# A change to a kernel

A Trainium2 kernel in raw Bass. Each change is traced through the code before it is run; then its result is given, and at the end why.

## The inputs

From the reference program:

~~~python
kernel_name = 'mk_hybrid_d2_jaxref_r8_7d5246'
~~~

The reference program's inputs, by name, type and shape:

~~~text
L0_attn_a_x: float32 [1, 1024, 256]
L0_attn_a_Wq: float32 [256, 256]
L0_attn_a_Wk: float32 [256, 256]
L0_attn_a_Wv: float32 [256, 256]
L0_attn_a_Wo: float32 [256, 256]
L0_attn_b_w_in: float32 [1024, 256]
L0_attn_b_w_out: float32 [256, 512]
L0_attn_b_conv_w: float32 [512, 1, 4]
L0_attn_b_conv_b: float32 [512]
L0_attn_b_D: float32 [512]
L0_ffn_w12: float32 [8, 256, 256]
L0_ffn_w3: float32 [8, 256, 128]
L0_ffn_router_w: float32 [8, 256]
L0_ffn_expert_bias: float32 [8]
L0_ffn_sw1: float32 [1024, 256]
L0_ffn_sw2: float32 [1024, 256]
L0_ffn_sw3: float32 [256, 1024]
L1_attn_a_A_log: float32 [256, 16]
L1_attn_a_D: float32 [256]
L1_attn_a_x_proj_w: float32 [160, 256]
L1_attn_a_dt_proj_w: float32 [256, 128]
L1_attn_a_dt_proj_b: float32 [256]
L1_attn_b_Wq: float32 [256, 4096]
L1_attn_b_Wk: float32 [256, 512]
L1_attn_b_Wv: float32 [256, 512]
L1_attn_b_Wo: float32 [4096, 256]
L1_attn_b_q_norm_w: float32 [128]
L1_attn_b_k_norm_w: float32 [128]
L1_ffn_gate_w: float32 [16, 256]
L1_ffn_wg: float32 [16, 256, 128]
L1_ffn_wu: float32 [16, 256, 128]
L1_ffn_wd: float32 [16, 128, 256]
~~~

## The kernel

This version passes the check below. Parts that the changes do not touch are left out, as marked.

~~~python
from contextlib import ExitStack
import concourse.bass as bass
from concourse import mybir
F32 = mybir.dt.float32
F32R = mybir.dt.float32r
BF16 = mybir.dt.bfloat16
U32 = mybir.dt.uint32
I32 = mybir.dt.int32
ALU = mybir.AluOpType
ACT = mybir.ActivationFunctionType
AX = mybir.AxisListType.X
P = 128
T, D = 1024, 256
NT = T // P
DC = D // P
HALF = 512
# ... lines 17 to 22 stand in the diff
        self.eng, self.sem, self.n = eng, sem, 0
    def then(self, ins):
        self.n += 1
        ins.then_inc(self.sem, 1)
        self.eng.wait_ge(self.sem, self.n)
class Sems:
    def __init__(self, nc, tag):
        self.nc, self.tag, self.all = nc, tag, []
    def __enter__(self):
        return self
    def __call__(self, name):
        self.all.append(self.nc.alloc_semaphore(f"{self.tag}_{name}"))
# ... lines 35 to 38 left out
class Core:
    def __init__(self, nc, ctx):
        def sb(name, shape, dt=F32):
            return ctx.enter_context(nc.sbuf_tensor(name, shape, dt))
        self.nc = nc
        self.x = sb("stream", [P, NT, D])
        self.xnT = sb("xnT", [P, DC, T])
        self.xnT_high = sb("xnT_high", [P, DC, T], F32R)
        self.xnT_low = sb("xnT_low", [P, DC, T], F32R)
        self.ident = sb("ident", [P, P])
        self.zeros = sb("zeros", [P, HALF], BF16)
        self.minus_half = sb("minus_half", [P, NT])
        self.acc = ctx.enter_context(nc.psum_tensor("acc", [P, 4, HALF], F32))
        self.aux = ctx.enter_context(nc.psum_tensor("aux", [P, 4, HALF], F32))
def start(i):
    return isinstance(i, int) and i == 0
def pipeline(eng, steps, stages, body, done=0, lead=None):
# ... lines 56 to 69 left out
def three(w_high, w_low, x_high, x_low):
    return ((w_high, x_high), (w_high, x_low), (w_low, x_high))
def constants(nc, core, x_dram):
    with ExitStack() as ctx:
        sem = ctx.enter_context(Sems(nc, "start"))
        x_in = sem("x_in")
        filled = sem("filled")
# ... lines 77 to 82 left out
        def _(pool):
            pool.memset(core.ident[:, :], 0.0).then_inc(filled, 1)
            pool.wait_ge(filled, 1)
            pool.affine_select(out=core.ident[:, :], in_=core.ident[:, :], compare_op=ALU.not_equal,
                               fill=1.0, base=0, pattern=[[-1, P]], channel_multiplier=1)
# ... lines 88 to 94 stand in the diff
        self.whole = whole
# ... lines 96 to 102 stand in the diff
        self.rstd_ready = sem("rstd_ready")
        self.xn_ready = sem("xn_ready")
        self.turned = sem("turned")
        self.xnT_ready = sem("xnT_ready")
        self.high_ready = sem("xnT_high_ready")
        self.low_ready = sem("xnT_low_ready")
    def vector(self, dve):
        c = self.core
        def statistics(q):
            for t in (2 * q, 2 * q + 1):
                dve.bn_stats(self.stats[:, t, :], c.x[:, t, :]).then_inc(self.stats_done, 1)
            for t in (2 * q, 2 * q + 1):
                dve.wait_ge(self.stats_done, t + 1)
                dve.bn_aggr(self.mv[:, t, :], self.stats[:, t, :]).then_inc(self.var_ready, 1)
# ... lines 117 to 123 stand in the diff
            pair = slice(2 * q * P, (2 * q + 2) * P)
            dve.tensor_tensor(c.xnT_low[:, :, pair], c.acc[:, q, :].rearrange("p (k t) -> p k t", k=DC),
                              c.xnT_high[:, :, pair].bitcast(F32), ALU.subtract).then_inc(self.low_ready, 1)
# ... lines 127 to 133 left out
    def gpsimd(self, pool):
        for q in range(NT // 2):
            two = slice(2 * q, 2 * q + 2)
            pool.wait_ge(self.var_ready, 2 * q + 2)
            pool.tensor_scalar(self.rstd[:, two], self.mv[:, two, 1], LN_EPS, None, ALU.add).then_inc(self.eps_added, 1)
# ... lines 139 to 150 left out
    def scalar(self, act):
        c = self.core
        for q in range(NT // 2):
            act.wait_ge(self.turned, q + 1)
            act.activation(c.xnT_high[:, :, 2 * q * P:(2 * q + 2) * P],
                           c.acc[:, q, :].rearrange("p (k t) -> p k t", k=DC), ACT.Copy).then_inc(self.high_ready, 1)
        for q in range(NT // 2 if self.whole else 0):
            act.wait_ge(self.low_ready, q + 1)
            act.activation(c.xnT[:, :, 2 * q * P:(2 * q + 2) * P],
                           c.acc[:, q, :].rearrange("p (k t) -> p k t", k=DC),
                           ACT.Copy).then_inc(self.xnT_ready, 1)
def ffn_layer(nc, core, tag, up_dram, down_dram, router_dram, bias_dram, slots_dram, y_dram, shared):
    routed = E - shared
    UP = DC * 2 * P
    SLOTS, HIDDEN = 4, 4
    STAGES = 6
# ... lines 167 to 177 stand in the diff
        steps = []
        def dense(i):
            steps.extend(("split", m) for m in splits.get(i, ()))
            steps.extend([("up", i), ("silu", i)])
            if i == 3:
                steps.extend([("round", 0), ("round", 1), ("round", 2)])
            elif i > 3 and i != FRONT:
# ... lines 185 to 194 stand in the diff
            if shared and s == 0:
# ... lines 196 to 211 stand in the diff
            sparse(s)
        dense(FRONT)
        sparse(TILES + 3)
# ... lines 215 to 228 stand in the diff
        if shared:
            w_high = sb("w_high", [P, SLOTS, UP + D], F32R)
            w_low = sb("w_low", [P, SLOTS, UP + D], F32R)
            silu_g = sb("silu_g", [P, 2, HALF])
            hidden = sb("hidden", [P, HIDDEN, HALF])
# ... lines 234 to 241 stand in the diff
        rank = sb("rank", [P, NT, routed])
        falling = sb("falling", [P, NT, routed])
        best = sb("best", [P, 2, NT, routed])
# ... lines 245 to 252 left out
        upto = sb("upto", [P, routed + 1])
        one_each = sb("one_each", [P, routed + 1])
        spot = sb("spot", [P, NT, routed])
# ... lines 256 to 274 stand in the diff
        shifted = sem("shifted")
        exp_ready = sem("exp_ready")
        mask_ready = sem("mask_ready")
# ... lines 278 to 287 stand in the diff
        w_low_by_pool = sem("w_low_by_pool")
        g_ready = sem("g_ready")
        u_ready = sem("u_ready")
# ... lines 291 to 293 left out
        low_ready = sem("low_ready")
        down_done = sem("down_done")
        xs_turned = sem("xs_turned")
# ... lines 297 to 301 left out
        y_ready = sem("y_ready")
        small = sem("small")
        added = sem("added")
        acc, aux = core.acc, core.aux
        def part_cols(s):
            return slice(0 if s < TILES else D, D + P if s >= 3 else D)
        def w_split(m):
            e = LOADS[m]
# ... lines 310 to 316 stand in the diff
        @block.sync
        def _(sp):
            sp.dma_start(w_router[:, :, :], router_dram).then_inc(router_in, 16)
            if bias_dram is not None:
                sp.dma_start(bias[:, :], bias_dram.rearrange("(a e) -> a e", a=1).to_broadcast([P, routed])).then_inc(router_in, 16)
            for m, e in enumerate(LOADS):
                if m >= STAGES:
                    sp.wait_ge(w_low_by_pool if by_pool[m - STAGES] else w_low_ready, low_count(m - STAGES))
                sp.dma_start(w[:, m % STAGES, 0:UP], up_dram[e:e + 1].rearrange("a p k n -> (a p) (k n)")).then_inc(w_in[m % STAGES], 16)
                sp.dma_start(w[:, m % STAGES, UP:], down_dram[e:e + 1].rearrange("a p n -> (a p) n")).then_inc(w_in[m % STAGES], 16)
            def load(s):
                sp.dma_start(xs[:, s % RING, :], slots_dram[s * P:(s + 1) * P, :]).then_inc(tile_in[s % RING], 16)
# ... lines 329 to 347 stand in the diff
            pool.memset(mask[:, NT:NT + 1, :], 0.0).then_inc(set_up, 1)
            pool.memset(one_each[:, :], 1.0).then_inc(set_up, 1)
            pool.memset(tiles[:, 0:1], 0.0).then_inc(set_up, 1)
            pool.iota(limits[:, :], [[P, LIMITS]], base=0, channel_multiplier=0,
# ... lines 352 to 358 stand in the diff
                if by_pool[m]:
                    split_high, split_low = w_split(m)
                    pool.wait_ge(w_high_ready, m + 1)
# ... lines 362 to 378 stand in the diff
                act.wait_ge(w_in[m % STAGES], 32 * (m // STAGES) + 32)
                if SLOTS <= LOADS[m] < shared:
                    act.wait_ge(down_done, 2 * (LOADS[m] - SLOTS) + 2)
                act.activation(w_split(m)[0], w[:, m % STAGES, :], ACT.Copy).then_inc(w_high_ready, 1)
            def silu(n):
                act.wait_ge(g_ready, n + 1)
                if n >= 2:
# ... lines 386 to 405 stand in the diff
                elif kind == "silu":
                    silu(n)
                elif kind == "share" and not shared:
                    act.wait_ge(shifted, 1)
                    act.activation(probs[:, :, :], select[:, :, :], ACT.Exp).then_inc(exp_ready, 1)
                elif kind == "round":
# ... lines 412 to 414 left out
                    act.activation(high[:, n % SLOTS], hidden[:, n % HIDDEN], ACT.Copy).then_inc(high_ready, 1)
                elif kind == "part":
                    cols = part_cols(n)
                    act.wait_ge(xs_turned, n + 1)
                    if n >= 3:
                        act.wait_ge(risen, n - 2)
                    act.activation(part_high[:, n % 3, cols], aux[:, n % 2, cols], ACT.Copy).then_inc(part_high_ready, 1)
                elif kind == "gate":
                    act.wait_ge(risen, n)
                    if n >= 4:
# ... lines 425 to 427 left out
                        act.activation(y_tile[:, m % 4, :], aux[:, 2 + n % 2, D:2 * D], ACT.Copy).then_inc(y_ready, 1)
# ... lines 429 to 433 left out
        def _(dve):
            def split(m):
                if not by_pool[m]:
                    split_high, split_low = w_split(m)
                    dve.wait_ge(w_high_ready, m + 1)
                    dve.tensor_tensor(split_low, w[:, m % STAGES, :], split_high.bitcast(F32),
                                      ALU.subtract).then_inc(w_low_ready, 1)
            def hide(n):
                dve.wait_ge(silu_ready, n + 1)
                dve.wait_ge(u_ready, n + 1)
                if n >= HIDDEN:
                    dve.wait_ge(low_ready, n - HIDDEN + 1)
# ... lines 446 to 456 stand in the diff
            def over(stat_ap):
                return stat_ap.unsqueeze(2).to_broadcast(wide)
            if shared:
                dve.wait_ge(exp_ready, 1)
                s.then(dve.tensor_scalar(select[:], select[:], 1.0, None, ALU.add))
                s.then(dve.reciprocal(probs[:], select[:]))
# ... lines 463 to 469 stand in the diff
                s.then(dve.tensor_tensor(rank[:], key, over((stat if j else top)[:]), ALU.is_equal))
                s.then(dve.tensor_tensor(rank[:], rank[:], falling[:], ALU.mult))
                s.then(dve.tensor_reduce(stat[:], rank[:], AX, ALU.max))
                s.then(dve.tensor_tensor(best[:, j], rank[:], over(stat[:]), ALU.is_equal))
# ... lines 474 to 484 stand in the diff
            dve.wait_ge(ranked, 1)
            few = [P, routed, LIMITS]
            s.then(dve.tensor_tensor(over_limit[:], count.unsqueeze(2).to_broadcast(few),
                                     limits[:].unsqueeze(1).to_broadcast(few), ALU.is_gt))
            s.then(dve.tensor_reduce(tiles[:, 1:], over_limit[:], AX, ALU.add))
            s.then(dve.tensor_tensor_scan(upto[:], one_each[:], tiles[:], 0.0, ALU.mult, ALU.add))
            s.then(dve.scalar_tensor_tensor(spot[:], upto[:, 0:routed].unsqueeze(1).to_broadcast(wide), float(P), before,
# ... lines 492 to 503 stand in the diff
                    s.then(dve.reciprocal(stat[:], stat[:]))
                    s.then(dve.tensor_tensor(probs[:], probs[:], over(stat[:]), ALU.mult))
                dve.wait_ge(index_ready, 1)
                s.then(dve.tensor_tensor(pick[:], best[:], probs[:].unsqueeze(1).to_broadcast(both), ALU.mult))
                s.then(dve.tensor_reduce(share[:], pick[:], AX, ALU.add))
                s.then(dve.tensor_tensor(stat[:], share[:, 0, :], share[:, 1, :], ALU.add))
# ... lines 510 to 515 stand in the diff
                elif kind == "hide":
                    hide(n)
                elif kind == "share":
                    shares()
                elif kind == "round":
                    dve.wait_ge(high_ready, n + 1)
                    dve.tensor_tensor(low[:, n % SLOTS], hidden[:, n % HIDDEN], high[:, n % SLOTS].bitcast(F32),
                                      ALU.subtract).then_inc(low_ready, 1)
                elif kind == "part":
                    cols = part_cols(n)
# ... lines 526 to 531 stand in the diff
                        dve.wait_ge(xs_turned, n)
                    dve.tensor_tensor(s_hidden[:, (n - 1) % 3, :], s_silu[:, n % 2, :], aux[:, 2 + n % 2, P:2 * P],
                                      ALU.mult).then_inc(s_hidden_ready, 1)
# ... lines 535 to 542 stand in the diff
                    dve.tensor_tensor(core.x[:, 2 * q:2 * q + 2, :], core.x[:, 2 * q:2 * q + 2, :],
                                      acc[:, q, :].rearrange("p (t d) -> p t d", t=2), ALU.add).then_inc(added, 1)
        @block.tensor
        def _(pe):
            expert = {}
            def choose():
                if len(expert) < TILES:
                    s = len(expert)
                    expert[s] = pe.value_load(tile_expert[0:1, s:s + 1], min_val=0, max_val=routed - 1)
            def up(n):
# ... lines 553 to 563 stand in the diff
                        pe.wait_ge(part_low_ready, TILES + 2 + g)
                    if n == FRONT + 1:
                        pe.wait_ge(y_ready, TILES - 1 + (1 - g))
                    for k in range(DC):
                        cols = slice(k * 2 * P + g * P, k * 2 * P + (g + 1) * P)
                        tokens = slice(n % 2 * HALF, (n % 2 + 1) * HALF)
# ... lines 570 to 579 stand in the diff
                pe.wait_ge(low_ready, n + 1)
                for t in range(NT // 2):
                    tile = n % 2 * (NT // 2) + t
# ... lines 583 to 587 left out
            def turn(s):
                if shared and s == 0:
                    pe.wait_ge(silu_ready, FRONT - 1)
                elif shared and s == 1:
                    pe.wait_ge(hidden_ready, FRONT - 1)
                elif s >= 2:
                    pe.wait_ge(part_low_ready, s - 1)
                if s < TILES:
                    pe.wait_ge(tile_in[s % RING], 16 * (s // RING) + 16)
# ... lines 597 to 601 left out
                last.then_inc(xs_turned, 1)
# ... lines 603 to 605 left out
            def rise(s):
                if s == 1:
# ... lines 608 to 620 stand in the diff
                    pe.wait_ge(y_ready, s - 5)
                pe.wait_ge(part_low_ready, s)
                r = (s - 1) % 3
                if s - 1 < TILES:
                    for k in range(DC):
                        rows = slice(k * P, (k + 1) * P)
# ... lines 627 to 629 left out
                if s >= 4:
                    for m, (a, b) in enumerate(three(part_high[:, r, D:], part_low[:, r, D:],
                                                     *sparse_weights(s - 4, slice(UP, UP + D)))):
                        last = pe.matmul(aux[:, 2 + s % 2, D:2 * D], a, b, start=m == 0, stop=m == 2)
# ... lines 634 to 647 stand in the diff
                up(1)
            pe.wait_ge(mask_ready, 1)
            pe.matmul(acc[:, 1, 0:(NT + 1) * routed], earlier[:, :], mask[:, :, :].rearrange("p t e -> p (t e)"),
# ... lines 651 to 656 left out
            if not shared:
                pe.wait_ge(experts_ready, 1)
# ... lines 659 to 665 stand in the diff
            for kind, n in steps:
                if kind == "up":
# ... lines 668 to 681 left out
def gqa_layer(nc, core, wq_dram, wkv_dram, wo_dram, norm_w_dram, cos_dram, sin_dram):
    with ExitStack() as ctx:
        def sb(name, shape, dt=F32):
            return ctx.enter_context(nc.sbuf_tensor(f"gqa_{name}", shape, dt))
        sem = ctx.enter_context(Sems(nc, "gqa"))
        norm = Norm(nc, core, ctx, sem, "gqa", whole=False)
# ... lines 688 to 765 left out
        acc, aux = core.acc, core.aux
# ... lines 767 to 771 left out
        def width(j):
# ... lines 773 to 777 left out
        def upto(value, total):
# ... lines 779 to 825 left out
        def _(pool):
# ... lines 827 to 831 left out
            pool.affine_select(out=below[:, :], in_=below[:, :], compare_op=ALU.is_ge, fill=-BIG,
                               base=0, pattern=[[-1, P]], channel_multiplier=1).then_inc(made, 1)
# ... lines 834 to 863 left out
        def _(act):
# ... lines 865 to 881 left out
            def split(i, j):
                if j % NT == 0:
                    h = 4 * i + j // NT
                    s = j // NT % 2
                    act.wait_ge(w_q_in[s], 16 * (2 * i + j // (2 * NT)) + 16)
                    if not (start(i) and j < 2 * NT):
                        act.wait_ge(projected, 2 * h - 2)
                    act.activation(w_q_high[:, s, :], w_q[:, s, :], ACT.Copy).then_inc(w_q_high_ready, 1)
# ... lines 890 to 1007 left out
            def split(i, j):
                if j % NT == 0:
                    s = j // NT % 2
                    dve.wait_ge(w_q_high_ready, 4 * i + j // NT + 1)
                    dve.tensor_tensor(w_q_low[:, s, :], w_q[:, s, :], w_q_high[:, s, :].bitcast(F32), ALU.subtract).then_inc(w_q_low_ready, 1)
# ... lines 1013 to 1153 left out
STACK = 3 * HD0
UNITS = 12
def masked_attention_layer(nc, core, wq_dram, wk_dram, wv_dram, wo_dram, slots_dram):
    SCALE = 1.0 / T ** 0.5
    HALVES = (0, 2, 1, 3)
    LOADS = 6
    LAG = 6
    RING = 6
# ... lines 1162 to 1167 left out
        steps, units = [], PAIRS * UNITS
# ... lines 1169 to 1193 left out
    steps = order()
    def places():
        place, before, had, left = {}, {}, [None] * 3, [0.0] * 3
        pe = dve = act = 0.0
        for kind, n in steps:
# ... lines 1199 to 1221 left out
    with ExitStack() as ctx:
        def sb(name, shape, dt=F32):
            return ctx.enter_context(nc.sbuf_tensor(f"mat_{name}", shape, dt))
        sem = ctx.enter_context(Sems(nc, "mat"))
        norm = Norm(nc, core, ctx, sem, "mat", whole=False)
# ... lines 1227 to 1231 left out
        after = sb("after", [P, P])
# ... lines 1233 to 1264 left out
        w_low_ready = sem("w_low_ready")
        wo_in = sem("wo_in")
        ones_in = sem("ones_in")
        cleared = sem("cleared")
# ... lines 1269 to 1276 left out
        low_ready = sem("low_ready")
# ... lines 1278 to 1306 left out
        acc, aux = core.acc, core.aux
        slots = [acc[:, 0:2, :], acc[:, 2:4, :], aux[:, 0:2, :]]
        place, before = places()
# ... lines 1310 to 1321 left out
        def _(sp):
# ... lines 1323 to 1326 left out
            for g in range(2):
                sp.dma_start(qk[64 * g + STACK:64 * g + STACK + 1, :, 1, :].bitcast(F32),
                             outT_head[0:1, :].unsqueeze(1).to_broadcast([1, PAIRS, T])).then_inc(ones_in, 16)
            def rows(p, side, r):
                return [qk[64 * g + r * HD0:64 * g + (r + 1) * HD0, p, side, :].bitcast(F32) for g in range(2)]
            def stack(p):
                sp.wait_ge(low_ready, 2 if p < PAIRS // 2 else 4)
                half = p // 4
                for side, parts in ((0, (high, high, low)), (1, (high, low, high))):
                    for r, part in enumerate(parts):
                        for g in range(2):
                            a = (2 * (p % 4) + g) * HD0
                            sp.dma_start(rows(p, side, r)[g], part[a:a + HD0, 2 * side + half, :].bitcast(F32)).then_inc(qk_in[p], 16)
            for p in range(3):
                stack(p)
            for p in range(PAIRS):
                sp.wait_ge(row_ready, p + 1)
                for g in range(2):
                    sp.dma_start(qk[64 * g + STACK:64 * g + STACK + 1, p, 0, :].rearrange("a (t q) -> a t q", t=NT).bitcast(F32),
                                 row[g * NT:(g + 1) * NT, p % 2, :].bitcast(F32)).then_inc(row_in[p % 2], 16)
# ... lines 1347 to 1354 stand in the diff
            pool.memset(outT_head[0:1, :], 1.0).then_inc(made, 1)
            norm.gpsimd(pool)
# ... lines 1357 to 1362 left out
            pool.iota(masked_keys[:, :], [[-P, NT]], base=T - 1, channel_multiplier=-1,
                      allow_small_or_imprecise_dtypes=True).then_inc(made, 1)
            pool.memset(v_now[:, :, :, HD0:HD0 + 1], 1.0).then_inc(made, 1)
            pool.wait_ge(made, 9)
            for g in range(2):
                rows = slice(64 * g, 64 * g + 64)
                pool.affine_select(out=pick[rows], in_=pick[rows], compare_op=ALU.not_equal, fill=1.0,
                                   base=0, pattern=[[64, 2], [-1, P]], channel_multiplier=1).then_inc(made, 1)
                pool.wait_ge(made, 10 + 3 * g)
                pool.affine_select(out=below[rows], in_=below[rows], compare_op=ALU.is_ge, fill=-BIG,
                                   base=0, pattern=[[64, 2], [-1, P]], channel_multiplier=1).then_inc(made, 1)
                pool.wait_ge(made, 11 + 3 * g)
                pool.affine_select(out=below_k[rows], in_=below_k[rows], compare_op=ALU.is_ge, fill=-BIG,
                                   base=0, pattern=[[-64, 2], [1, P]], channel_multiplier=-1).then_inc(made, 1)
                pool.wait_ge(made, 12 + 3 * g)
            pool.affine_select(out=top[:, :], in_=top[:, :], compare_op=ALU.not_equal, fill=BIG,
                               base=-(T - 1), pattern=[[P, NT]], channel_multiplier=1).then_inc(made, 1)
            pool.affine_select(out=after[:, :], in_=after[:, :], compare_op=ALU.is_ge, fill=1.0,
                               base=0, pattern=[[1, P]], channel_multiplier=-1).then_inc(made, 1)
# ... lines 1382 to 1515 left out
        def _(pe):
# ... lines 1517 to 1519 left out
            for n, m in enumerate(HALVES):
                if n >= 2:
                    pe.wait_ge(low_ready, n - 1)
                for h in range(2):
                    for k in range(DC):
                        cols = slice(m * P, (m + 1) * P)
                        tokens = slice(h * HALF, (h + 1) * HALF)
# ... lines 1527 to 1530 left out
            for t in range(NT):
                for k in range(DC):
                    tokens = slice(t * P, (t + 1) * P)
# ... lines 1534 to 1557 left out
            def add_mask(s, at, mask):
                for j in range(2):
                    for g in range(2):
                        rows = slice(64 * g, 64 * g + 64)
                        last = pe.matmul(s[:, g, at:at + P], pick[rows, j, :], mask[rows, j, :], start=False, stop=j == 1)
                return last
            def query(n):
# ... lines 1565 to 1570 left out
                for g in range(2):
                    rows = slice(64 * g, 64 * g + STACK)
# ... lines 1573 to 1680 left out
def conv_layer(nc, core, in_dram, out_dram, channel_dram):
    with ExitStack() as ctx:
        def sb(name, shape, dt=F32):
            return ctx.enter_context(nc.sbuf_tensor(f"conv_{name}", shape, dt))
        sem = ctx.enter_context(Sems(nc, "conv"))
        norm = Norm(nc, core, ctx, sem, "conv", whole=False)
# ... lines 1687 to 1700 left out
        w_low_ready = sem("w_low_ready")
# ... lines 1702 to 1711 left out
        acc, aux = core.acc, core.aux
# ... lines 1713 to 1776 left out
        def _(pe):
# ... lines 1778 to 1782 left out
            for f in range(NC + 2):
                if f < NC:
                    pe.wait_ge(w_low_ready, f + 1)
                    for w, done, read in ((0, xi_done, xi_ready), (1, gate_done, gate_ready)):
                        if f >= 1:
                            pe.wait_ge(read, f)
                        for h in range(2):
                            for k in range(DC):
                                tokens = slice(h * HALF, (h + 1) * HALF)
# ... lines 1792 to 1803 left out
def scan_layer(nc, core, in_dram, bc_dram, dt_dram, channel_dram, a_log_dram):
    with ExitStack() as ctx:
        def sb(name, shape, dt=F32):
            return ctx.enter_context(nc.sbuf_tensor(f"scan_{name}", shape, dt))
        sem = ctx.enter_context(Sems(nc, "scan"))
        norm = Norm(nc, core, ctx, sem, "scan")
# ... lines 1810 to 1833 left out
        low_ready = sem("low_ready")
        bc_done = sem("bc_done")
        split = sem("split")
# ... lines 1837 to 1852 left out
        y_ready = sem("y_ready")
        y_turned = sem("y_turned")
        added = sem("added")
        acc, aux = core.acc, core.aux
# ... lines 1857 to 1972 left out
        def _(pe):
# ... lines 1974 to 2013 left out
            for q in range(NT // 2):
                pe.wait_ge(y_ready, DC)
# ... lines 2016 to 2020 left out
def store(nc, core, out_dram):
    with ExitStack() as ctx:
        stored = ctx.enter_context(nc.semaphore("stored"))
        block = ctx.enter_context(nc.Block())
        @block.sync
        def _(sp):
# ... lines 2027 to 2034 stand in the diff
        masked_attention_layer(nc, core, a["a0_wq"], a["a0_wk"], a["a0_wv"], a["a0_wo"], slots_dram)
        ffn_layer(nc, core, "f1", a["f0_up"], a["f0_down"], a["f0_router"], a["f0_bias"], slots_dram, y_dram, 8)
# ... lines 2037 to 2043 left out
def layouts(inputs):
    import numpy as np
    i = {k: np.asarray(v) for k, v in inputs.items()}
    def rows(w):
# ... lines 2048 to 2097 left out
~~~

## The check

Each version is built for the chip and then run in the instruction-level simulator with its race detector on. The run must end, and the outputs must be finite and agree with the reference within bounds. A version can fail by a data race, a semaphore race, a deadlock, NaN or inf, wrong values, a read of memory that it has not written, or a refusal by the build. The simulator fills memory that was never written with NaN and refuses most reads of bytes that still belong to an earlier tile. The race detector takes semaphore waits and drains, with what follows from them, as order. Queue order serves between TensorE's matmuls and transposes, except in the row-tile case below; on another engine it does not order a compute instruction's write after an earlier compute instruction's read, whatever the distance. It also counts as data races, when nothing orders them, two engines on one PSUM bank and 32-partition quadrant, reads included; two matmuls from different row tiles of one tiling mode into one bank and quadrant; and two Pool instructions in which different Q7 cores both read or both write the same 16 partitions, the cores being counted from each operand's start partition. A wait on an engine's compute instruction covers its earlier compute instructions. Most reads of SBUF or PSUM bytes last written under another tensor's name are refused, padding included.

## Change 1, to the kernel above

~~~diff
--- before.py
+++ after.py
@@ -17,6 +17,7 @@
 LN_EPS = 1e-5
 E = 16
 FFN_TILES = 2 * NT + E - 1
+ROW = D + 16
 BIG = 1e30
 class Steps:
     def __init__(self, eng, sem):
@@ -88,7 +89,7 @@
             pool.memset(core.zeros[:, :], 0.0)
             pool.memset(core.minus_half[:, :], -0.5)
 class Norm:
-    def __init__(self, nc, core, ctx, sem, tag, whole=True):
+    def __init__(self, nc, core, ctx, sem, tag, whole=True, width=D):
         def sb(name, shape, dt=F32):
             return ctx.enter_context(nc.sbuf_tensor(f"{tag}_{name}", shape, dt))
         self.core = core
@@ -96,7 +97,7 @@
         self.stats = sb("ln_stats", [P, NT, 6])
         self.mv = sb("ln_mean_var", [P, NT, 2])
         self.rstd = sb("ln_rstd", [P, NT])
-        self.xn = sb("ln_xn", [P, NT, D])
+        self.xn = sb("ln_xn", [P, NT, width])
         self.stats_done = sem("stats_done")
         self.var_ready = sem("var_ready")
         self.eps_added = sem("eps_added")
@@ -117,7 +118,7 @@
         def scale(q):
             dve.wait_ge(self.rstd_ready, q + 1)
             for t in (2 * q, 2 * q + 1):
-                dve.tensor_scalar(self.xn[:, t, :], c.x[:, t, :], self.mv[:, t, 0:1], self.rstd[:, t:t + 1],
+                dve.tensor_scalar(self.xn[:, t, 0:D], c.x[:, t, :], self.mv[:, t, 0:1], self.rstd[:, t:t + 1],
                                   ALU.subtract, ALU.mult).then_inc(self.xn_ready, 1)
         def low(q):
             dve.wait_ge(self.high_ready, q + 1)
@@ -167,11 +168,11 @@
     RING = 8
     TILES = 2 * NT + routed - 1
     LIMITS = T // P
-    FRONT = 10
-    LOADS = (0, 8, 9, 1, 10, 11, 2, 12, 13, 3, 14, 15, 4, 5, 6, 7) if shared else tuple(range(E))
+    FRONT = 8
+    LOADS = (8, 9, 0, 10, 11, 1, 12, 13, 2, 14, 15, 3, 4, 5, 6, 7) if shared else tuple(range(E))
     place = {e: m for m, e in enumerate(LOADS)}
-    by_pool = [e >= shared and (shared > 0 or e < E // 2) for e in LOADS]
-    splits = {2: (4, 5, 6), 3: (7, 8), 4: (9, 10), 5: (11,), 6: (12,), 7: (13,), 9: (14,)}
+    by_pool = [e >= shared if shared else e < 6 for e in LOADS]
+    splits = {2: (8, 9, 10), 3: (11,), 5: (12,), 6: (13,)}
     def low_count(m):
         return sum(by_pool[i] == by_pool[m] for i in range(m + 1))
     def order():
@@ -185,10 +186,10 @@
                 steps.append(("round", i - 1))
             steps.append(("hide", i))
             if i == 3:
-                steps.extend([("down", 0), ("down", 1), ("share", 0)])
+                steps.extend([("share", 0), ("down", 0), ("down", 1)])
             elif 3 < i < FRONT or i >= FRONT + 2:
                 steps.append(("down", i - 2))
-            steps.extend(("back", t) for t in {12: (0,), 13: (1, 2), 14: (3, 4), 15: (5,)}.get(i, ()))
+            steps.extend(("back", t) for t in {11: (0,), 12: (1,), 13: (2,), 14: (3,)}.get(i, ()))
         def sparse(s):
             if s < TILES + 3:
                 steps.extend([("turn", s), ("part", s)])
@@ -196,16 +197,16 @@
                 steps.append(("round", FRONT - 1))
             if shared and s < 2:
                 steps.append(("down", FRONT - 2 + s))
-            if shared and s == 2:
-                steps.append(("split", 15))
+            if shared and s in (4, 8):
+                steps.append(("split", 13 + s // 4))
             if s >= 1:
                 steps.extend([("rise", s), ("gate", s)])
         if not shared:
-            steps.extend(("split", m) for m in range(E // 2, E))
+            steps.extend(("split", m) for m in range(8, E))
             steps.append(("share", 0))
             for s in range(TILES + 4):
                 sparse(s)
-            return steps + [("back", t) for t in range(NT)]
+            return steps + [("back", q) for q in range(NT // 2)]
         for i in range(2, FRONT):
             dense(i)
         for s in range(TILES + 3):
@@ -215,14 +216,14 @@
         for i in range(FRONT + 1, 2 * shared):
             dense(i)
         steps.append(("round", 2 * shared - 1))
-        steps.extend([("back", 6), ("back", 7), ("down", 2 * shared - 2), ("down", 2 * shared - 1)])
+        steps.extend([("down", 2 * shared - 2), ("down", 2 * shared - 1)])
         return steps
     steps = order()
     with ExitStack() as ctx:
         def sb(name, shape, dt=F32):
             return ctx.enter_context(nc.sbuf_tensor(f"{tag}_{name}", shape, dt))
         sem = ctx.enter_context(Sems(nc, tag))
-        norm = Norm(nc, core, ctx, sem, tag, whole=False)
+        norm = Norm(nc, core, ctx, sem, tag, whole=False, width=ROW)
         w = sb("w", [P, STAGES, UP + D])
         ws_high = sb("ws_high", [P, routed, UP + D], F32R)
         ws_low = sb("ws_low", [P, routed, UP + D], F32R)
@@ -234,8 +235,9 @@
             high = sb("high", [P, SLOTS, HALF], F32R)
             low = sb("low", [P, SLOTS, HALF], F32R)
         w_router = sb("w_router", [P, DC, routed])
-        w_router_high = sb("w_router_high", [P, DC, routed], F32R)
-        w_router_low = sb("w_router_low", [P, DC, routed], F32R)
+        w_router_parts = sb("w_router_parts", [P, DC, 2 * routed], F32R)
+        logitsT = sb("logitsT", [2 * routed, T])
+        fold = sb("fold", [2 * routed, routed])
         bias = sb("bias", [P, routed])
         probs = sb("probs", [P, NT, routed])
         select = sb("select", [P, NT, routed])
@@ -256,19 +258,31 @@
         pick = sb("pick", [P, 2, NT, routed])
         index = sb("index", [P, 2, NT], U32)
         tile_number = sb("tile_number", [1, TILES])
-        passed = sb("passed", [1, TILES, routed])
+        passed = sb("passed", [P, TILES, routed])
+        ends = sb("ends", [P, 2, routed])
+        slot_number = sb("slot_number", [P, TILES])
+        begun = sb("begun", [P, 2, TILES])
+        aside = sb("aside", [P, TILES])
+        y_index = sb("y_index", [P, TILES], U32)
         tile_expert = sb("tile_expert", [1, TILES], I32)
         share = sb("share", [P, 2, NT])
-        xs = sb("xs", [P, RING, D])
+        second = sb("second", [P, NT, ROW])
+        xs = sb("xs", [P, RING, ROW])
         part_high = sb("part_high", [P, 3, D + P], F32R)
         part_low = sb("part_low", [P, 3, D + P], F32R)
         s_silu = sb("s_silu", [P, 2, P])
         s_hidden = sb("s_hidden", [P, 3, P])
         y_tile = sb("y_tile", [P, 4, D])
-        y_back = (norm.xn, core.xnT[:, :, :].rearrange("p k (a d) -> p (k a) d", d=D))
+        y_back = (norm.xn[:, :, 0:D], core.xnT[:, :, :].rearrange("p k (a d) -> p (k a) d", d=D))
         router_in = sem("router_in")
         w_router_high_ready = sem("w_router_high_ready")
         w_router_low_ready = sem("w_router_low_ready")
+        fold_ready = sem("fold_ready")
+        logitsT_done = sem("logitsT_done")
+        logitsT_ready = sem("logitsT_ready")
+        second_ready = sem("second_ready")
+        aside_ready = sem("aside_ready")
+        y_index_ready = sem("y_index_ready")
         set_up = sem("set_up")
         iota_done = sem("iota_done")
         logits_ready = sem("logits_ready")
@@ -278,10 +292,11 @@
         ranked = sem("ranked")
         index_ready = sem("index_ready")
         experts_ready = sem("experts_ready")
+        ends_ready = sem("ends_ready")
         scattered = sem("scattered")
         tile_in = [sem(f"tile_in{r}") for r in range(RING)]
         y_stored = [sem(f"y_stored{r}") for r in range(4)]
-        gathered = [sem(f"gathered{t}") for t in range(NT)]
+        gathered = [sem(f"gathered{q}") for q in range(NT // 2)]
         w_in = [sem(f"w_in{r}") for r in range(STAGES)]
         w_high_ready = sem("w_high_ready")
         w_low_ready = sem("w_low_ready")
@@ -310,7 +325,7 @@
             if e >= shared:
                 return ws_high[:, e - shared, :], ws_low[:, e - shared, :]
             return w_high[:, e % SLOTS, :], w_low[:, e % SLOTS, :]
-        logits = aux[:, 2, 0:NT * routed].rearrange("p (t e) -> p t e", e=routed)
+        logits = acc[:, 0, 0:NT * routed].rearrange("p (t e) -> p t e", e=routed)
         before = acc[:, 1, 0:NT * routed].rearrange("p (t e) -> p t e", e=routed)
         count = acc[:, 1, NT * routed:(NT + 1) * routed]
         block = ctx.enter_context(nc.Block())
@@ -329,19 +344,24 @@
             sp.wait_ge(scattered, 16 * 2 * NT)
             for s in range(RING):
                 load(s)
-            for s in range(1, TILES + 5):
-                if s + RING - 1 < TILES:
-                    sp.wait_ge(xs_turned, s)
-                    load(s + RING - 1)
-                if s >= 5:
-                    n = s - 5
-                    sp.wait_ge(y_ready, n + 1)
-                    sp.dma_start(y_dram[n * P:(n + 1) * P, :], y_tile[:, n % 4, :]).then_inc(y_stored[n % 4], 16)
+            for s in range(1, TILES - RING + 1):
+                sp.wait_ge(xs_turned, s)
+                load(s + RING - 1)
+            for r in range(4):
+                sp.wait_ge(y_stored[r], 16 * ((TILES - r + 3) // 4))
+            for q in range(NT // 2):
+                for j in range(2):
+                    rows = y_dram[j * T + 2 * q * P:j * T + (2 * q + 2) * P, :]
+                    sp.dma_start(y_back[j][:, 2 * q:2 * q + 2, :], rows.rearrange("(a p) d -> p a d", p=P)).then_inc(gathered[q], 16)
         @block.gpsimd
         def _(pool):
-            for t in range(NT):
-                pool.iota(falling[:, t, :], [[-1, routed]], base=routed, channel_multiplier=0,
+            pool.iota(falling[:, :, :], [[0, NT], [-1, routed]], base=routed, channel_multiplier=0,
+                      allow_small_or_imprecise_dtypes=True).then_inc(iota_done, 1)
+            for j, to in enumerate((norm.xn, second)):
+                pool.iota(to[:, :, D:], [[P, NT], [0, ROW - D]], base=j * T, channel_multiplier=1,
                           allow_small_or_imprecise_dtypes=True).then_inc(iota_done, 1)
+            pool.tensor_tensor(fold[:, :], core.ident[0:2 * routed, 0:routed], core.ident[0:2 * routed, routed:2 * routed],
+                               ALU.add).then_inc(fold_ready, 1)
             norm.gpsimd(pool)
             pool.memset(ones[:, :], 1.0).then_inc(set_up, 1)
             pool.memset(earlier[:, :], 0.0).then_inc(set_up, 1)
@@ -352,7 +372,9 @@
                       allow_small_or_imprecise_dtypes=True).then_inc(set_up, 1)
             pool.iota(tile_number[:, :], [[1, TILES]], base=0, channel_multiplier=0,
                       allow_small_or_imprecise_dtypes=True).then_inc(set_up, 1)
-            pool.wait_ge(set_up, 7)
+            pool.iota(slot_number[:, :], [[P, TILES]], base=0, channel_multiplier=1,
+                      allow_small_or_imprecise_dtypes=True).then_inc(set_up, 1)
+            pool.wait_ge(set_up, 8)
             pool.affine_select(out=earlier[:, :], in_=earlier[:, :], compare_op=ALU.is_ge, fill=1.0,
                                base=0, pattern=[[-1, P]], channel_multiplier=1).then_inc(set_up, 1)
             for m in range(E):
@@ -362,17 +384,18 @@
                     pool.tensor_tensor(split_low, w[:, m % STAGES, :], split_high.bitcast(F32),
                                        ALU.subtract).then_inc(w_low_by_pool, 1)
             pool.wait_ge(index_ready, 1)
+            pool.wait_ge(iota_done, 3)
+            pool.wait_ge(norm.xn_ready, NT)
+            pool.wait_ge(second_ready, 1)
             for t in range(NT):
-                for j in range(2):
+                for j, rows in enumerate((norm.xn, second)):
                     pool.indirect_dma_start(slots_dram[:, :], bass.IndirectOffsetOnAxis(index[:, j, t:t + 1], 0),
-                                            norm.xn[:, t, :], None).then_inc(scattered, 16)
-            pool.wait_ge(scattered, 16 * 2 * NT)
-            for r in range(4):
-                pool.wait_ge(y_stored[r], 16 * ((TILES - r + 3) // 4))
-            for t in range(NT):
-                for j in range(2):
-                    pool.indirect_dma_start(y_back[j][:, t, :], None, y_dram[0:TILES * P, :],
-                                            bass.IndirectOffsetOnAxis(index[:, j, t:t + 1], 0)).then_inc(gathered[t], 16)
+                                            rows[:, t, :], None).then_inc(scattered, 16)
+            for s in range(TILES):
+                pool.wait_ge(y_index_ready, s + 1)
+                pool.wait_ge(y_ready, s + 1)
+                pool.indirect_dma_start(y_dram[:, :], bass.IndirectOffsetOnAxis(y_index[:, s:s + 1], 0),
+                                        y_tile[:, s % 4, :], None).then_inc(y_stored[s % 4], 16)
         @block.scalar
         def _(act):
             def split(m):
@@ -386,20 +409,26 @@
                     act.wait_ge(hidden_ready, n - 1)
                 act.activation(silu_g[:, n % 2], aux[:, n % 2 * 2, :], ACT.Silu).then_inc(silu_ready, 1)
             act.wait_ge(router_in, 32 if bias_dram is not None else 16)
-            act.activation(w_router_high[:, :, :], w_router[:, :, :], ACT.Copy).then_inc(w_router_high_ready, 1)
-            split(0)
+            act.activation(w_router_parts[:, :, 0:routed], w_router[:, :, :], ACT.Copy).then_inc(w_router_high_ready, 1)
+            for m in range(4):
+                split(m)
             norm.scalar(act)
+            for h in range(2):
+                act.wait_ge(logitsT_done, h + 1)
+                act.activation(logitsT[:, h * HALF:(h + 1) * HALF], aux[0:2 * routed, 2 + h, :], ACT.Copy).then_inc(logitsT_ready, 1)
+            for m in (4, 5):
+                split(m)
             if shared:
-                split(1)
-                split(2)
                 act.wait_ge(logits_ready, 1)
                 act.activation(select[:, :, :], logits, ACT.Exp, scale=-1.0).then_inc(exp_ready, 1)
-                split(3)
+            for m in (6, 7):
+                split(m)
+            if shared:
                 silu(0)
+            act.wait_ge(norm.xn_ready, NT)
+            act.activation(second[:, :, 0:D], norm.xn[:, :, 0:D], ACT.Copy).then_inc(second_ready, 1)
+            if shared:
                 silu(1)
-            else:
-                for m in range(1, E // 2):
-                    split(m)
             for kind, n in steps:
                 if kind == "split":
                     split(n)
@@ -446,11 +475,11 @@
                 dve.tensor_tensor(hidden[:, n % HIDDEN], silu_g[:, n % 2], aux[:, n % 2 * 2 + 1, :],
                                   ALU.mult).then_inc(hidden_ready, 1)
             dve.wait_ge(w_router_high_ready, 1)
-            dve.tensor_tensor(w_router_low[:, :, :], w_router[:, :, :], w_router_high[:, :, :].bitcast(F32),
+            dve.tensor_tensor(w_router_parts[:, :, routed:], w_router[:, :, :], w_router_parts[:, :, 0:routed].bitcast(F32),
                               ALU.subtract).then_inc(w_router_low_ready, 1)
             norm.vector(dve)
             if shared:
-                split(0)
+                split(2)
             s = Steps(dve, small)
             wide = [P, NT, routed]
             both = [P, 2, NT, routed]
@@ -463,7 +492,7 @@
                 s.then(dve.tensor_tensor(select[:], probs[:], bias[:, :].unsqueeze(1).to_broadcast(wide), ALU.add))
             else:
                 dve.wait_ge(logits_ready, 1)
-            dve.wait_ge(iota_done, NT)
+            dve.wait_ge(iota_done, 1)
             key = select[:] if shared else logits
             for j in range(2):
                 s.then(dve.tensor_reduce((stat if j else top)[:], key, AX, ALU.max))
@@ -474,11 +503,11 @@
                 if j == 0:
                     s.then(dve.scalar_tensor_tensor(select[:], best[:, 0], -BIG, key, ALU.mult, ALU.add))
                     key = select[:]
-            dve.wait_ge(set_up, 8)
+            dve.wait_ge(set_up, 9)
             dve.tensor_tensor(mask[:, 0:NT, :], best[:, 0], best[:, 1], ALU.add).then_inc(mask_ready, 1)
             if shared:
                 hide(0)
-                split(3)
+                split(5)
                 hide(1)
             else:
                 dve.tensor_tensor(select[:], logits, over(top[:]), ALU.subtract).then_inc(shifted, 1)
@@ -492,12 +521,22 @@
                                             ALU.mult, ALU.add))
             s.then(dve.tensor_tensor(pick[:], best[:], spot[:].unsqueeze(1).to_broadcast(both), ALU.mult))
             dve.tensor_reduce(index[:], pick[:], AX, ALU.max).then_inc(index_ready, 1)
+            many = [1, TILES, routed]
+            s.then(dve.tensor_tensor(passed[0:1], upto[0:1, 1:].unsqueeze(1).to_broadcast(many),
+                                     tile_number[:].unsqueeze(2).to_broadcast(many), ALU.is_le))
+            s.then(dve.tensor_reduce(tile_number[:], passed[0:1], AX, ALU.add))
+            dve.tensor_scalar(tile_expert[:], tile_number[:], routed - 1.0, None, ALU.min).then_inc(experts_ready, 1)
+            s.then(dve.tensor_scalar(ends[:, 0], upto[:, 0:routed], float(P), None, ALU.mult))
+            dve.tensor_tensor(ends[:, 1], ends[:, 0], count, ALU.add).then_inc(ends_ready, 1)
             def shares():
-                many = [1, TILES, routed]
-                s.then(dve.tensor_tensor(passed[:], upto[0:1, 1:].unsqueeze(1).to_broadcast(many),
-                                         tile_number[:].unsqueeze(2).to_broadcast(many), ALU.is_le))
-                s.then(dve.tensor_reduce(tile_number[:], passed[:], AX, ALU.add))
-                dve.tensor_scalar(tile_expert[:], tile_number[:], routed - 1.0, None, ALU.min).then_inc(experts_ready, 1)
+                each = [P, TILES, routed]
+                dve.wait_ge(ends_ready, 1)
+                for b in range(2):
+                    s.then(dve.tensor_tensor(passed[:], ends[:, b].unsqueeze(1).to_broadcast(each),
+                                             slot_number[:].unsqueeze(2).to_broadcast(each), ALU.is_le))
+                    s.then(dve.tensor_reduce(begun[:, b], passed[:], AX, ALU.add))
+                s.then(dve.tensor_tensor(aside[:], begun[:, 1], begun[:, 0], ALU.subtract))
+                dve.tensor_scalar(aside[:], aside[:], 2.0 * T, 2.0 * T, ALU.mult, ALU.add).then_inc(aside_ready, 1)
                 if not shared:
                     dve.wait_ge(exp_ready, 1)
                     s.then(dve.tensor_reduce(stat[:], probs[:], AX, ALU.add))
@@ -510,6 +549,7 @@
                 s.then(dve.tensor_scalar(stat[:], stat[:], 1e-9 if shared else 1e-20, None, ALU.add))
                 s.then(dve.reciprocal(stat[:], stat[:]))
                 s.then(dve.tensor_tensor(share[:], share[:], stat[:].unsqueeze(1).to_broadcast([P, 2, NT]), ALU.mult))
+                dve.wait_ge(aside_ready, 1)
             for kind, n in steps:
                 if kind == "split":
                     split(n)
@@ -526,6 +566,10 @@
                     dve.wait_ge(part_high_ready, n + 1)
                     dve.tensor_tensor(part_low[:, n % 3, cols], aux[:, n % 2, cols], part_high[:, n % 3, cols].bitcast(F32),
                                       ALU.subtract).then_inc(part_low_ready, 1)
+                    if n < TILES:
+                        dve.wait_ge(tile_in[n % RING], 16 * (n // RING) + 16)
+                        dve.tensor_tensor(y_index[:, n:n + 1], xs[:, n % RING, D:D + 1], aside[:, n:n + 1],
+                                          ALU.add).then_inc(y_index_ready, 1)
                 elif kind == "gate" and n - 1 < TILES:
                     dve.wait_ge(s_silu_ready, n)
                     if n >= 4:
@@ -535,8 +579,10 @@
                 elif kind == "back":
                     dve.wait_ge(gathered[n], 32)
                     for j in range(2):
-                        s.then(dve.scalar_tensor_tensor(core.x[:, n, :], y_back[j][:, n, :], share[:, j, n:n + 1],
-                                                        core.x[:, n, :], ALU.mult, ALU.add))
+                        for t in (2 * n, 2 * n + 1):
+                            last = dve.scalar_tensor_tensor(core.x[:, t, :], y_back[j][:, t, :], share[:, j, t:t + 1],
+                                                            core.x[:, t, :], ALU.mult, ALU.add)
+                        s.then(last)
             if shared:
                 for q in range(4):
                     dve.wait_ge(down_done, 2 * shared - 1 + q // 2)
@@ -553,11 +599,9 @@
                 e = n // 2
                 if n % 2 == 0:
                     pe.wait_ge(w_low_ready, low_count(place[e]))
-                if n == 5:
+                if n == 3:
                     pe.wait_ge(experts_ready, 1)
                 for g, ready in ((0, g_ready), (1, u_ready)):
-                    if n == 1 and g == 0:
-                        pe.wait_ge(exp_ready, 1)
                     if n >= 2:
                         pe.wait_ge(hidden_ready if g else silu_ready, n - 1)
                     if n == FRONT:
@@ -570,10 +614,10 @@
                         for m, (a, b) in enumerate(three(w_high[:, e % SLOTS, cols], w_low[:, e % SLOTS, cols],
                                                          core.xnT_high[:, k, tokens], core.xnT_low[:, k, tokens])):
                             last = pe.matmul(aux[:, n % 2 * 2 + g, :], a, b, start=k + m == 0, stop=(k, m) == (DC - 1, 2))
-                        if 5 <= n < FRONT:
+                        if 3 <= n < FRONT:
                             choose()
                     last.then_inc(ready, 1)
-                if 5 <= n < FRONT:
+                if 3 <= n < FRONT:
                     choose()
             def down(n):
                 s = n // 2 % SLOTS
@@ -608,13 +652,11 @@
                     if shared:
                         pe.wait_ge(hidden_ready, FRONT)
                     else:
-                        pe.wait_ge(w_low_ready, E // 2)
-                    pe.wait_ge(w_low_by_pool, E // 2)
+                        pe.wait_ge(w_low_ready, E - sum(by_pool))
+                    pe.wait_ge(w_low_by_pool, sum(by_pool))
                 elif s == 2:
                     if shared:
                         pe.wait_ge(silu_ready, FRONT)
-                    else:
-                        pe.wait_ge(shifted, 1)
                 else:
                     pe.wait_ge(s_hidden_ready, min(s - 2, TILES))
                 if s >= 6:
@@ -634,14 +676,20 @@
                 last.then_inc(risen, 1)
             norm.tensor(pe)
             pe.wait_ge(w_router_low_ready, 1)
+            for q in range(NT // 2):
+                pe.wait_ge(norm.low_ready, q + 1)
+                for k in range(DC):
+                    tokens = slice(2 * q * P, (2 * q + 2) * P)
+                    for m, x in enumerate((core.xnT_high, core.xnT_low)):
+                        last = pe.matmul(aux[0:2 * routed, 2 + q // 2, q % 2 * D:(q % 2 + 1) * D], w_router_parts[:, k, :],
+                                         x[:, k, tokens], start=k + m == 0, stop=k + m == DC)
+                if q % 2:
+                    last.then_inc(logitsT_done, 1)
+            pe.wait_ge(fold_ready, 1)
             for t in range(NT):
-                pe.wait_ge(norm.low_ready, t // 2 + 1)
-                for k in range(DC):
-                    rows = slice(t * P, (t + 1) * P)
-                    for m, (a, b) in enumerate(three(core.xnT_high[:, k, rows], core.xnT_low[:, k, rows],
-                                                     w_router_high[:, k, :], w_router_low[:, k, :])):
-                        last = pe.matmul(aux[:, 2, t * routed:(t + 1) * routed], a, b, start=k + m == 0,
-                                         stop=(k, m) == (DC - 1, 2))
+                pe.wait_ge(logitsT_ready, t // 4 + 1)
+                last = pe.matmul(acc[:, 0, t * routed:(t + 1) * routed], logitsT[:, t * P:(t + 1) * P], fold[:, :],
+                                 start=True, stop=True)
             last.then_inc(logits_ready, 1)
             if shared:
                 up(0)
@@ -659,7 +707,7 @@
                 for s in range(TILES):
                     choose()
             def clear():
-                pe.wait_ge(index_ready, 1)
+                pe.wait_ge(ends_ready, 1)
                 for q in range(4):
                     pe.matmul(acc[:, q, :], core.zeros[:, 0:P], core.zeros[:, :], start=True, stop=True,
                               skip_group_check=True)
@@ -1347,8 +1395,8 @@
                 if p < PAIRS - 3:
                     stack(p + 3)
             nothing = core.zeros[:, :].bitcast(F32)
-            sp.dma_start(slots_dram[0:FFN_TILES * P, :].rearrange("(s p) d -> p s d", p=P),
-                         nothing.unsqueeze(1).to_broadcast([P, FFN_TILES, D])).then_inc(cleared, 16)
+            sp.dma_start(slots_dram.rearrange("r w -> (r w)").rearrange("(s p d) -> p s d", p=P, d=ROW // 2),
+                         nothing[:, 0:ROW // 2].unsqueeze(1).to_broadcast([P, 2 * FFN_TILES, ROW // 2])).then_inc(cleared, 16)
             sp.wait_ge(cleared, 16)
         @block.gpsimd
         def _(pool):
@@ -2027,8 +2075,8 @@
             sp.dma_start(out_dram.rearrange("(n p) d -> p n d", p=P), core.x[:, :, :]).then_inc(stored, 16)
             sp.wait_ge(stored, 16)
 def build(nc, a, out_dram):
-    slots_dram = nc.dram_tensor("tokens_by_slot", (FFN_TILES * P, D), F32, kind="Internal").ap()
-    y_dram = nc.dram_tensor("outputs_by_slot", (FFN_TILES * P, D), F32, kind="Internal").ap()
+    slots_dram = nc.dram_tensor("tokens_by_slot", (FFN_TILES * P, ROW), F32, kind="Internal").ap()
+    y_dram = nc.dram_tensor("outputs_by_choice", (4 * T, D), F32, kind="Internal").ap()
     with ExitStack() as ctx:
         core = Core(nc, ctx)
         constants(nc, core, a["x"])
~~~

### Trace

1. The hunks in order.
 - `ROW = D + 16` = 272; `Norm` takes `width`, and `xn` becomes [P, 8, 272] in the FFN layers.
 - FRONT 8, new `LOADS`, `by_pool`, `splits`; "back" works per pair.
 - New tensors: `w_router_parts`, `logitsT`, `fold`, `ends`, `slot_number`, `begun`, `aside`, `y_index`, `second`.
 - Sync: loads, then plain gathers from `y_dram` rows j*T + token.
 - Pool: tags in columns D.., `fold`, scatter of tagged rows, scatter of y by `y_index`.
 - Scalar: split order, `logitsT` copies, `second`.
 - Vector: passed/ends/aside/y_index.
 - Tensor: router as transposed logits in `aux` banks 2 and 3, folded into `acc` bank 0.
 - The attention layer's clear, and the DRAM shapes.

2. Clear of `slots_dram`. Its size is FFN_TILES*128*272 floats. The view "(s p d)" with p=128, d=136 gives s = 2*31 = 62, matching `2 * FFN_TILES`. `nothing` is zeros [P,512] bf16 bitcast to [P,256] f32, of which 0:136 is read. Shapes agree. Runs are 544 bytes, 62 per partition, 8 partitions per engine: far below 65,535 descriptors. f1 runs after this; whether another FFN layer clears again cannot be seen, but stale slots would only matter through their tag. A second FFN (16 routed, TILES 31; f1 has 8 routed, TILES 23) would find f1's rows in unused slots, finite.

3. Unused slots. Tag 0 plus `aside`. For slot number v, `begun[:,0]` counts experts whose start <= v, `begun[:,1]` counts those whose end <= v. A used slot lies in exactly one expert: begun1 - begun0 = -1, so aside = -1*2048 + 2048 = 0. An unused slot: 0, aside = 2048. A stale tag up to 2047 gives at most 4095, within 4T = 4096 rows. Empty experts add to both. Thus duplicates exist only among unused rows: tag 0 for many unused slots gives row 2048 for all of them. Could those writes race? Duplicate destinations inside one DMA and across different tiles' DMAs go to row 2048 unordered. Pool issues up to four `y_stored` DMAs in flight; tile s waits `y_ready` s+1 only. Does the detector treat indirect destinations as the whole `y_dram[:, :]`? The old scatter into `slots_dram[:, :]` was likewise 2*NT unordered indirect DMAs into one AP, passing; so whole-AP overlap is not counted between indirect scatters. Actual row overlap would be at row 2048; those rows are never read. With f1 the stale tags are 0 (cleared), so the overlaps are certain if the detector resolves indices; the printed lines do not decide that.

4. Tags. `pool.iota(to[:, :, D:], [[P, NT],[0,16]], base=j*T, channel_multiplier=1)` gives j*1024 + 128*t + p. The sync reads `rows` 2qP.. for j, "(a p) d -> p a d": row j*T + (2q+a)*128 + p, matching. xn columns 0:D are written by vector, D.. by Pool; `second` 0:D by ACT. `pool.wait_ge(iota_done, 3)` and `second_ready` precede the scatter, and `xn_ready` NT too. Does PE's transpose read xn 0:D only? That lines in Norm.tensor (left out) index by k columns; no full read shown. y_index = tag + aside, float32 written to U32: at most 4095, exact.

5. `fold`: Pool `tensor_tensor(fold[:, :], ident[0:2r, 0:r], ident[0:2r, r:2r])`. r=8: 16 rows, [16,8]; r=16: 32 rows. ident row i, column e or r+e: correct. Both operands start at partition 0. ident comes from an earlier block. Pool operation reads 16 or 32 partitions; cores align.

6. Router. `aux[0:2r, 2+q//2, (q%2)*256:...]` with stationary `w_router_parts[:, k, :]` [128, 2r] and moving [128, 256]. Start per q at m=k=0, stop at k+m==DC, i.e. k=1,m=1, =2. k=0,m=1 gives sum 1: neither; k=1,m=0 sum 1. Good. q=1 in the same bank restarts: its first_mm clears bits of the bank, but q=0's group has finished. Data stays. `logitsT_done` after q=1 and 3; ACT reads bank 2 while PE writes bank 3: different banks. The sum now includes low*low, harmless. Does `aux` hold live norm data? Transposes use `acc` by q. Low reads `acc[:, q]` then `norm.low_ready`.

7. Fold matmul: `acc[:, 0, t*r:...]`, stationary `logitsT[:, 128 tokens]` [2r,128], moving fold [2r, r], fp32. Out [128, r]. It writes acc bank 0, last read by DVE `low(0)` and ACT; PE waited `low_ready` 4. ACT's high(q) precedes low(q). whole=False, so no later ACT read. K=16 fp32 is row group 0; other matmuls have K=128. `logits` now in acc bank 0: 8*8=64 or 8*16=128 columns. Who writes acc bank 0 next? `clear()`, waiting `ends_ready`. The last DVE reader of `logits` for not shared: select subtract at `shifted`, before index; DVE waits follow from a completion later on the same engine. Shared: ACT reads logits with `exp_ready`, which DVE waits on before `ranked`. The mask matmul writes acc bank 1 only. Fine. `clear` previously waited on `index_ready`; now `ends_ready`, after `count` is read. `before` read earlier. Good.

8. `up(0)` for shared: aux banks 0,1; `up(1)` banks 2,3, formerly logits in bank 2 guarded by `exp_ready`. Now bank 2/3 hold logitsT source, read by ACT before `logitsT_ready`; PE waited `logitsT_ready` t//4+1 = 2. Ordered.

9. Weight splits, shared. LOADS = (8,9,0,10,11,1,...): by_pool = T,T,F,T,T,F,T,T,F,T,T,F,F,F,F,F. low_count(2)=1: DVE split(2), then split(5); `up(0)` waits `w_low_ready` 1; up(2) expert 1 place 5 → 2. In `steps`, splits {2: 8,9,10; 3: 11; 5: 12; 6: 13}, then s in 4,8 → 14,15. ACT order 0..7 then 8..15: contiguous, so `w_high_ready` m+1 is right. Stage waits: load m≥6 waits low_count(m-6).
 - ACT splits 4..7 before silu(0): split 6 needs load 6, needing low of 0 by Pool; split 7 needs low of 1. Fine. split 8 needs low of 2 by DVE, done early; split 11 needs low of 5 (DVE split(5) after hide(0)); hide(0) needs silu(0). fine.
 - Slots: LOADS[12]=4, [13]=5, 14→6, 15→7; ACT waits `down_done` 2*(e-4)+2: e=4 needs 2, e=5 needs 4, e=6 needs 6, e=7 needs 8.
 - split 12 at i=5: the downs by then. i=3: down 0, 1; i=4: down 2; split precedes up 5. OK. split 13 at i=6 needs downs 0..3; i=5 gives down 3. OK. split 14 at s=4 needs downs 0..5: i=7 gives down 5. split 15 at s=8 needs 0..7: s=0,1 give downs 6, 7. Up(8) is expert 4, place 12, done. up(12), expert 6, comes after sparse. OK.

10. Pool blocked in m-loop: Pool needs `w_high_ready` 11 for m=10, before scatter. splits 8..10 at step i=2, ACT. ACT before that: `second` waits xn_ready, silu(1). Then split 8 etc.; split 10's load needs low of 4, Pool m=4. No cycle: Pool does 0,1,3,4,6,7,9,10. For m=9 `w_high_ready` 10, ACT: load 9 needs low 3. Index needs DVE, independent of Pool late work. m=8 and 11 are DVE splits in steps; load 14 needs low of 8, at i=2.
 Pool set_up waits precede; DVE `ranked` needs mask and `set_up` 9, counted 8 plus affine 1: ones, earlier, mask, one_each, tiles, limits, tile_number =7, slot_number 8. Good. ones_done by iota_done count 1: is DVE's wait satisfiable by different iotas? Pool instructions in order; falling completes first in issue order, but whether three increments on one semaphore without ordering are a "semaphore race" matters: Q7 cores start N+1 early, but the instruction completes when all eight cores are done, with queue order FIFO. The check counts a wait as covering earlier ones on the engine, so 1 means falling.

11. Not shared: by_pool e<6: 6 Pool, 10 DVE. ACT splits 0..7, loads 6,7 need Pool lows 0,1. DVE splits: for shared False, DVE split 6, 7 must appear somewhere: steps contain `range(8, E)`; previously by_pool was e<8 and steps range(8,E), so 0..7 were all Pool. 
 - The DVE program is printed in full from `def split(m)` to the step loop. Its splits are `split(2)` under `if shared`, `split(5)` under `if shared`, and step splits. In the non-shared branch only `shifted` follows `else`.
 - With `steps.extend(("split", m) for m in range(8, E))` DVE runs m = 8..15: eight increments of `w_low_ready`. m = 6 and 7 are neither Pool's (e < 6) nor in `steps`.
 - ACT does round 6 and 7 with `for m in (6, 7): split(m)`, so `w_high_ready` stays right, but no engine writes `ws_low` for experts 6 and 7.

12. Consequence. In `rise(1)` PE runs `pe.wait_ge(w_low_ready, E - sum(by_pool))` = 16 - 6 = 10. The only incrementer is DVE's `split`, eight times. Sync's load waits remain satisfied: load 12 wants `low_count(6)` = 1, load 15 wants `low_count(8)` + 1 = 4, all at most 8. Pool's count 6 is met. So PE stops at 8 of 10, `risen` never comes, and ACT and DVE wait behind it. The old constants were 8 and 8, which agreed.

13. Is the non-shared form run? The calls at lines 2037 to 2043 are left out; the printed call passes 8. `FFN_TILES = 2 * NT + E - 1` is sized for 16 routed experts, the optional `bias_dram` and the separate softmax path all exist for shared = 0, and the conv, scan and gqa layers are also called only in those lines. The form is almost surely used.

14. Weighing. The shared layer traces clean through its slots, tags and banks; its doubtful place is the repeated row 2048. The non-shared layer waits for ten increments where eight exist, on every schedule. The forecast is a hang in that layer's `rise(1)`.

Verdict before the run: it deadlocks (chance of passing: 8 in 100).

### Result

The version failed with a data race.

~~~text
RaceCondition: Single-core race (core 0)
READ(f1_xs) without proper synchronization with prior op WRITE(f1_xs) that updates f1_tile_in0 to 32, but this READ only waited on f1_tile_in0 >= 16 since its last clear or decrement (192 increments before that are not counted). The prior op is SDMA packets on HWDGE queue of SP (qSPDynamicHW) engines 0,1,2,3,4,5,6,7,8,9,10,11,12,13,14,15 (#162 on engine 0).
Prior Instruction I-2819 :  SP DMACopy wait:S[f1_xs_turned]>=1 out=[dt.float32@f1_xs_set:[[2176, 128], [1, 272]]] in=[dt.float32@tokens_by_slot_set+278528:[[272, 128], [1, 272]]] queue=qSPDynamicHW mode=Copy oob_is_err=True cce_op=AluOpType.bypass single_packet=False ant_dge_precooked=True  update:S[f1_tile_in0]+=16
Current Instruction I-3593 : DVE TensorTensor wait:S[f1_tile_in0]>=16 out=[dt.uint32@f1_y_index_set:[[23, 128], [1, 1]]] in=[dt.float32@f1_xs_set+256:[[2176, 128], [1, 1]], dt.float32@f1_aside_set:[[23, 128], [1, 1]]] op=AluOpType.add  update:S[f1_y_index_ready]++1
~~~

## Trying a fix

The message pairs I-2819, SP's second load of `f1_xs` slot 0 (`f1_xs_turned` >= 1, `f1_tile_in0` to 32), with I-3593, the DVE add that reads column 256, the tag, after `f1_tile_in0` >= 16. The change made DVE a second reader of `xs`, through `y_index`. But `load(s + RING - 1)`, which overwrites tile s-1, waits only for `xs_turned`, PE's reads, so it may run before DVE's read. SP has to wait for `y_index_ready` >= s, which counts the tags of tiles 0 to s-1; a private copy of tags would need the same order at its own read. This serves every ring slot and both layer forms. Separately, steps 11 and 12 hold: without shared experts DVE never splits 6 and 7, so they are added in its `else` branch.

~~~diff
--- before.py
+++ after.py
@@ -347,4 +347,5 @@
             for s in range(1, TILES - RING + 1):
                 sp.wait_ge(xs_turned, s)
+                sp.wait_ge(y_index_ready, s)
                 load(s + RING - 1)
             for r in range(4):
@@ -512,4 +513,6 @@
             else:
                 dve.tensor_tensor(select[:], logits, over(top[:]), ALU.subtract).then_inc(shifted, 1)
+                split(6)
+                split(7)
             dve.wait_ge(ranked, 1)
             few = [P, routed, LIMITS]
~~~

Each reload now follows both readers of its slot. Tile s-1's tag needs only an earlier load, and `aside` is made before the parts, so no cycle forms. The added splits bring `w_low_ready` to ten in the order 6 to 15, as `low_count` expects; loads 6 and 7 need only Pool's first lows. The remaining risk is the scatters that repeat row 2048, or a fault in left-out lines that the first race hid. Chance of passing: 77 in 100.

The patched version failed with a data race.

~~~text
RaceCondition: Single-core race (core 0)
WRITE(outputs_by_choice) without proper synchronization with prior op WRITE(outputs_by_choice) that updates f1_y_stored3 to 16, but this WRITE only waited on f1_y_stored3 >= 0 since its last clear or decrement (128 increments before that are not counted). Both are SDMA packets (numbered per (queue, engine) ring, over the whole run, in the order their producers registered them): prior is packets on SWDGE queue 0 (qPoolDynamic) engines 0,1,2,3,4,5,6,7,8,9,10,11,12,13,14,15 (#19 on engine 0); current is packets on SWDGE queue 0 (qPoolDynamic) engines 13,14,15 (#21 on engine 0): the two DMAs spray [cut]
[cut]
~~~

### A second try, on top of the first

The run shows the first fault gone: `f1_xs` is no longer named, and one that it hid now appears. The prior write counts `f1_y_stored3` to 16, so it is tile 3's scatter, waited on only at 0; the current write is a later Pool scatter on engines 13, 14 and 15, whose tile the cut text does not give, likely unused tail slots. An unused slot has `aside` = 0 * 2048 + 2048 and the cleared tag 0, hence row 2048 in every such tile, and `pool` waits for no earlier scatter. Step 3 left this undecided. A wait would leave repeats within one DMA, and stale tags can repeat too. Instead slot v gets its own row: `aside` becomes 0 if used, otherwise 2T + v, and the maximum with the tag discards stale tags. `y_dram` then needs 2T + FFN_TILES * P rows.

~~~diff
--- before.py
+++ after.py
@@ -540,5 +540,6 @@
                     s.then(dve.tensor_reduce(begun[:, b], passed[:], AX, ALU.add))
                 s.then(dve.tensor_tensor(aside[:], begun[:, 1], begun[:, 0], ALU.subtract))
-                dve.tensor_scalar(aside[:], aside[:], 2.0 * T, 2.0 * T, ALU.mult, ALU.add).then_inc(aside_ready, 1)
+                s.then(dve.tensor_scalar(slot_number[:], slot_number[:], 2.0 * T, None, ALU.add))
+                dve.scalar_tensor_tensor(aside[:], aside[:], 1.0, slot_number[:], ALU.add, ALU.mult).then_inc(aside_ready, 1)
                 if not shared:
                     dve.wait_ge(exp_ready, 1)
@@ -573,5 +574,5 @@
                         dve.wait_ge(tile_in[n % RING], 16 * (n // RING) + 16)
                         dve.tensor_tensor(y_index[:, n:n + 1], xs[:, n % RING, D:D + 1], aside[:, n:n + 1],
-                                          ALU.add).then_inc(y_index_ready, 1)
+                                          ALU.max).then_inc(y_index_ready, 1)
                 elif kind == "gate" and n - 1 < TILES:
                     dve.wait_ge(s_silu_ready, n)
@@ -2080,5 +2081,5 @@
 def build(nc, a, out_dram):
     slots_dram = nc.dram_tensor("tokens_by_slot", (FFN_TILES * P, ROW), F32, kind="Internal").ap()
-    y_dram = nc.dram_tensor("outputs_by_choice", (4 * T, D), F32, kind="Internal").ap()
+    y_dram = nc.dram_tensor("outputs_by_choice", (2 * T + FFN_TILES * P, D), F32, kind="Internal").ap()
     with ExitStack() as ctx:
         core = Core(nc, ctx)
~~~

Used slots keep their distinct tags below 2048, and unused ones take distinct rows from 2048 to at most 6015, inside the 6016 rows, so no two writes meet. Tags are at most 2047, hence the maximum picks the right side, exactly in fp32. The bump of `slot_number` follows its last reader through `s.then`. What remains is a fault in later layers or left-out lines, such as the reuse of `y_tile`. Chance of passing: 80 in 100.

The patched version passed the check.

The pass shows both reported races gone with both patches applied; this is the simulator's check, not a chip. Together the patches cure both; they give up reloading `xs` before the tag read and add 1920 rows to `y_dram`. `split(6)` and `split(7)` had no run of their own. "`pool` waits for no earlier scatter" is too broad: through `y_ready`, it likely follows tile s - 4's, by left-out lines.

## Why change 1 failed

The first rule is the checker's, and the Trainium skill's overview agrees that engines run unsynchronized and are ordered by semaphores: a reload must follow each reader's completion. Before the change the only printed count guarding a reload was `xs_turned`, and no reader beyond the transposes that it counts is printed.

The second rule: two DMAs that write the same bytes need a wait or a drain between them that shows the first one complete. The Trainium skill's DMA page says that even one engine's queue does not order writes. Before the change, Sync stored tile n at rows n * P onward, so no two tiles shared a row.

A chip could be harmed by the first fault: if load 8 lands first, tile 0's outputs go to rows named by tile 8's tags. The repeated row 2048 would have left the outputs alone, since the gathers read rows 0 to 2047 only. Neither was run on a chip.

The trace in hindsight. No step visited the reuse of the `xs` ring. Step 1 reduced the place to "Sync: loads", and step 4 closed the tag after checking its value and writers, without asking who overwrites it. Step 14's claim that the shared layer "traces clean through its slots" is therefore false for the `xs` ring.

Setting `sp.wait_ge(xs_turned, s)` beside the new operand `xs[:, n % RING, D:D + 1]` would have shown that the count comes from TensorE and cannot cover a later VectorE read.

Steps 11 and 12 recount correctly: eight `w_low_ready` increments against a wait for ten. The hang itself was never run; both failing runs ended with races in f1, and the patched version adds the two missing splits.

Step 3 found the repeated row 2048 and left open whether the detector resolves indices. The run after the first try fits that it does, and the patched version, with a row for each unused slot, passed.

In step 10 "ones_done" names nothing in the code; the semaphore meant is `iota_done`. Step 3's "tile s waits `y_ready` s+1 only" is false too: the Pool loop also has `pool.wait_ge(y_index_ready, s + 1)`.

To carry over. When a change adds a reader on another engine to a ring buffer, check that the wait before the slot's reload covers that reader's completion as well; a wait for the data's arrival does not protect it from the next load. When it scatters rows by index, count the unused entries as writes too: where two DMAs would write one row, give the entries rows of their own or wait for the first DMA's completion, and keep the indices within one DMA distinct.
